# A change to a kernel

A Trainium2 kernel in raw Bass. Each change is traced through the code before it is run; then its result is given, and at the end why.

## The inputs

From the reference program:

~~~python
kernel_name = 'mk_seq_preln_d2_jaxref_r4_7ef2dd'
~~~

The reference program's inputs, by name, type and shape:

~~~text
L0_attn_x: float32 [16, 512, 256]
L0_attn_w_lhs: float32 [1, 1, 256]
L0_attn_w_rhs: float32 [1, 1, 256]
L0_ffn_kernel: bfloat16 [256, 256]
L0_ffn_input_scale: float32 [1]
L0_ffn_kernel_scale: float32 [1]
L0_ffn_bias: bfloat16 [256]
L1_attn_norm_w: float32 [256]
L1_attn_norm_b: float32 [256]
L1_attn_in_proj_w: float32 [1024, 256]
L1_attn_in_proj_b: float32 [1024]
L1_attn_conv_w: float32 [512, 1, 4]
L1_attn_conv_b: float32 [512]
L1_attn_x_proj_w: float32 [32, 512]
L1_attn_x_proj_b: float32 [32]
L1_attn_dt_proj_w: float32 [512, 512]
L1_attn_dt_proj_b: float32 [512]
L1_attn_A_log: float32 [512, 16]
L1_attn_D_param: float32 [512]
L1_attn_out_proj_w: float32 [256, 512]
L1_attn_out_proj_b: float32 [256]
L1_ffn_gate_w: float32 [8, 256]
L1_ffn_experts_gate_up: float32 [8, 704, 256]
L1_ffn_experts_down: float32 [8, 256, 352]
L1_ffn_shared_gate_w: float32 [704, 256]
L1_ffn_shared_up_w: float32 [704, 256]
L1_ffn_shared_down_w: float32 [256, 704]
L1_ffn_shared_expert_gate_w: float32 [1, 256]
~~~

## The kernel

This version passes the check below. Parts that the changes do not touch are left out, as marked.

~~~python
import concourse.bass as bass
from concourse import mybir
from contextlib import ExitStack
NB, T, D = 16, 512, 256
P = 128
TT = T // P
DC = D // P
DI = 512
MC = DI // P
NS = 16
TAPS = 4
E, I, SI = 8, 352, 704
NT = NB * TT
SLOTS_T = NT * 2 + E
# ... lines 15 to 19 left out
u32 = mybir.dt.uint32
# ... lines 21 to 23 left out
class Banks:
    def __init__(self, tensors, full):
        self.tensors, self.full = tensors, full
        self.fills, self.last = [0] * len(full), [None] * len(full)
        self.uses = {}
    def add(self, name, bank, *readers):
        self.uses[name] = (bank, self.fills[bank], self.last[bank], readers)
        self.fills[bank] += 1
        self.last[bank] = name
    def may_fill(self, eng, name, b, done, before):
        bank, _, last, _ = self.uses[name]
        if last:
            for sem, i in self.uses[last][3]:
                done(eng, sem, b, i)
        else:
            for sem, _ in self.uses[self.last[bank]][3]:
                before(eng, sem, b)
    def filled(self, eng, name, b):
        bank, fills = self.uses[name][:2]
        eng.wait_ge(self.full[bank], b * self.fills[bank] + 2 + fills)
    def fill_sem(self, name):
        return self.full[self.uses[name][0]]
    def __getitem__(self, name):
        return self.tensors[self.uses[name][0]]
# ... lines 48 to 53 stand in the diff
    top = ExitStack()
    with top:
        def psb(name, shape, dt=fp32):
            return top.enter_context(nc.sbuf_tensor(name, shape, dt))
        taken = []
        def sem(name):
            taken.append(nc.alloc_semaphore(name=name))
            return taken[-1]
        ident = psb("ident", [P, P])
        identb = psb("identb", [P, P], bf16)
        oh = psb("oh", [P, 2, NT, E])
        topw = psb("topw", [P, NT, 2])
        sharew = psb("sharew", [P, NT])
        banks = [top.enter_context(nc.psum_tensor(f"bank{k}", [P, 512], fp32)) for k in range(8)]
# ... lines 68 to 74 stand in the diff
        def sb(name, shape, dt=fp32):
            return ctx.enter_context(nc.sbuf_tensor(name, shape, dt))
        w_in = sb("w_in", [P, DC, 2 * DI])
        w_dt = sb("w_dt", [P, MC, DI])
        w_x = sb("w_x", [P, MC, 2 * NS])
        w_out = sb("w_out", [P, MC, D])
        w_gate = sb("w_gate", [P, DC, E + 1])
        kern = sb("kern", [P, DC, D], bf16)
        kq = sb("kq", [P, DC, D], bf16)
# ... lines 84 to 86 left out
        fbias = sb("fbias", [P, D], bf16)
# ... lines 88 to 95 left out
        half, eps = sb("half", [P, TT]), sb("eps", [P, TT])
# ... lines 97 to 142 left out
        sems = {}
# ... lines 144 to 150 left out
        def S(name):
            name = PLACE.get(name, (name,))[0]
            if name not in sems:
                sems[name] = sem(name)
            return sems[name]
# ... lines 156 to 172 left out
        def done(eng, name, b, i=None):
# ... lines 174 to 176 left out
            eng.wait_ge(S(name), b * (n * k) + k * (2 + i))
        def before(eng, name, b, i=0):
# ... lines 179 to 182 left out
            eng.wait_ge(S(name), b * (n * k) + k * (1 + i))
        front = Banks(banks[0:3], [sem(f"front_full{k}") for k in range(3)])
        late = Banks(banks[3:4], [sem("late_full")])
        scan = Banks(banks[4:6], [sem(f"scan_full{k}") for k in range(2)])
# ... lines 187 to 230 left out
        w_loaded, a_loaded, zero_ready, xs_zeroed = sem("w_loaded"), sem("a_loaded"), sem("zero_ready"), sem("xs_zeroed")
        waited = sem("waited")
        id_zero, id_ready, iota_ready = sem("id_zero"), sem("id_ready"), sem("iota_ready")
        consts, kq_chain, amat_ready = sem("consts"), sem("kq_chain"), sem("amat_ready")
# ... lines 235 to 243 left out
        def ap(t):
            return t if isinstance(t, bass.AP) else t[tuple(slice(None) for _ in t.shape)]
        def start_at_one(eng, names, bank_sems=()):
            for name in names:
                eng.sem_inc(S(name), UNIT.get(name, 1))
            for s in bank_sems:
                eng.sem_inc(s, 1)
        block = ctx.enter_context(nc.Block())
        @block.sync
        def _(sp_):
# ... lines 254 to 259 left out
            xs_v = xs_d.rearrange("(g p) d -> p g d", p=P)
            for g in range(0, SLOTS_T, 2):
                sp_.dma_start(xs_v[:, g:g + 2, :], zero[:, :].rearrange("p (g d) -> p g d", g=2)).then_inc(xs_zeroed, 16)
            x_v = a["x"].rearrange("b (j p) d -> p (b j) d", p=P)
            x3_v, x4_v = (d.rearrange("(g p) d -> p g d", p=P) for d in (x3_d, x4_d))
            def load(b):
                before(sp_, "base_ready", b)
                sp_.dma_start(x[:, :, :], x_v[:, bass.ds(b * TT, TT), :]).then_inc(S("x_loaded"), 16)
            def rows(b, states):
# ... lines 269 to 272 left out
            def store(b, par):
                done(sp_, "x3_ready", b)
                sp_.dma_start(x3_v[:, bass.ds(b * TT, TT), :], base3[:, par, :, :]).then_inc(S("x3_stored"), 16)
                done(sp_, "x4_ready", b)
                sp_.dma_start(x4_v[:, bass.ds(b * TT, TT), :], x4[:, :, :]).then_inc(S("x4_stored"), 16)
            def turn(b, par, with_late=True, with_front=True):
                if with_front:
                    load(b + 1)
                done(sp_, "b_stored", b)
                rows(b, range(0, NS // 2))
                if with_late:
                    store(b - 1, 1 - par)
                rows(b, range(NS // 2, NS))
# ... lines 286 to 292 left out
            sp_.wait_ge(S("x3_stored"), 16 * (NB + 1))
            sp_.wait_ge(S("x4_stored"), 16 * (NB + 1))
            sp_.wait_ge(xs_zeroed, 16 * (SLOTS_T // 2))
        @block.gpsimd
        def _(pool):
            g = nc.gpsimd
            g.memset(zero[:, :], 0.0).then_inc(zero_ready, 1)
            g.memset(half[:, :], -0.5).then_inc(zero_ready, 1)
            g.memset(eps[:, :], EPS).then_inc(zero_ready, 1)
            g.memset(ident[:, :], 0.0).then_inc(id_zero, 1)
# ... lines 303 to 310 left out
            def rstd_of(b, n, mvn):
                done(pool, f"mv{n}", b)
                g.tensor_tensor(ve[:, mvn, :], mv[:, mvn, :, 1], eps[:, :], ALU.add).then_inc(S(f"ve{n}"), 1)
# ... lines 314 to 364 left out
        def _(act):
# ... lines 366 to 369 left out
            def front_of(b, par):
# ... lines 371 to 389 left out
                for k in range(2):
                    front.filled(act, f"ffn{k}", b)
                    f(yb[:, 2 * k:2 * k + 2, :], front[f"ffn{k}"][:, :].rearrange("p (j d) -> p j d", j=2), ACT.Copy,
                      scale=s_both[:, 0:1]).then_inc(S("yb_ready"), 1)
                yield AT["r4T"]
                for c in range(DC):
                    front.filled(act, f"r4T{c}", b)
                    f(r4T[:, c, :], front[f"r4T{c}"][:, :], ACT.Identity, bias=nb_[:, c:c + 1],
                      scale=nw[:, c:c + 1]).then_inc(S("r4T_ready"), 1)
# ... lines 399 to 447 left out
        def _(dve):
# ... lines 449 to 578 left out
            def late_of(b, par):
                for m in range(MC):
# ... lines 581 to 587 left out
                    v.tensor_tensor(zs[:, par, m, :], y2[:, m % 2, :], zs[:, par, m, :], ALU.mult).then_inc(S("y3_ready"), 1)
                for k in range(2):
# ... lines 590 to 594 left out
                    v.tensor_tensor(x3, late[f"out{k}"][:, :].rearrange("p (j d) -> p j d", j=2), x3, ALU.add).then_inc(S("x3_ready"), 1)
# ... lines 596 to 603 left out
                v.tensor_copy(lg[:, :, :], late["logit"][:, 0:TT * (E + 1)].rearrange("p (t e) -> p t e", e=E + 1)).then_inc(S("lg_ready"), 1)
                done(dve, "lg_ready", b)
                v.tensor_reduce(lmax[:, :], lg[:, :, 0:E], AX.X, ALU.max).then_inc(S("lmax_ready"), 1)
# ... lines 607 to 611 left out
                v.tensor_reduce(lsum[:, :], lexp[:, :, :], AX.X, ALU.add).then_inc(S("lsum_ready"), 1)
# ... lines 613 to 619 left out
                dve.sem_inc(waited, 1)
# ... lines 621 to 624 left out
                dve.sem_inc(waited, 1)
# ... lines 626 to 640 left out
                v.tensor_scalar(sg1[:, :], sg[:, :], 1.0, None, ALU.add).then_inc(S("sg1_ready"), 1)
# ... lines 642 to 644 left out
                v.tensor_copy(sharew[:, bass.ds(b * TT, TT)], sg2[:, :]).then_inc(S("routed"), 1)
            def scans(b, par, streams):
                def add_state(s, t):
                    scan.filled(dve, f"hT{s}.{t}", b)
                    hT, c = scan[f"hT{s}.{t}"], cT[:, par, t, s:s + 1]
                    if s == 0:
                        v.tensor_scalar(acc[:, t, :], hT[:, :], c, None, ALU.mult).then_inc(S("acc_ready"), 1)
                    else:
                        done(dve, "acc_ready", b, (s - 1) * TT + t)
                        v.scalar_tensor_tensor(acc[:, t, :], hT[:, :], c, acc[:, t, :], ALU.mult, ALU.add).then_inc(S("acc_ready"), 1)
# ... lines 655 to 671 left out
        def _(pe):
            mm, tr = nc.tensor.matmul, nc.tensor.transpose
# ... lines 674 to 797 left out
            def scans(b, par, streams):
                def transpose_state(s, t):
                    if t == 0:
                        done(pe, "scan_done", b, s * MC + MC - 1)
                    scan.may_fill(pe, f"hT{s}.{t}", b, done, before)
                    for m in range(MC):
                        last = tr(scan[f"hT{s}.{t}"][:, m * P:(m + 1) * P], h[:, s % 2, m, t * P:(t + 1) * P], ident[:, :])
                    last.then_inc(scan.fill_sem(f"hT{s}.{t}"), 1)
# ... lines 806 to 808 left out
                        for t in ((0, 1), (2,), (3,), ())[m]:
                            transpose_state(s - 1, t)
                    issue(streams, n)
                for t in range(TT):
# ... lines 813 to 819 stand in the diff
            return ctx.enter_context(nc.sbuf_tensor(name, shape, dt))
        def sems(name):
            return [sem(f"{name}{k}") for k in range(2)]
        IC = [(0, 128), (128, 128), (256, 96)]
        SC = [(c * P, min(P, SI - c * P)) for c in range((SI + P - 1) // P)]
        ND = 4
        w_gu = sb("w_gu", [P, E, DC, 2 * I])
        w_dn = sb("w_dn", [P, E, len(IC), D])
        w_su = sb("w_su", [P, DC, 2 * SI])
        w_sd = sb("w_sd", [P, len(SC), D])
        tri = sb("tri", [P, P])
        ones = sb("ones", [P, NT])
# ... lines 832 to 841 left out
        pos = sb("pos", [P, 2, NT], u32)
        tstart = sb("tstart", [1, SLOTS_T])
        eid, eidi = sb("eid", [1, SLOTS_T]), sb("eidi", [1, SLOTS_T], i32)
        idx = sb("idx", [P, ND, 2], u32)
        xrow = sb("xrow", [P, ND, D])
        w_loaded, w_sloaded = sem("ew_loaded"), sem("sw_loaded")
        waited = sem("waited_")
        tri_made, ones_made, tst_made, both_made = sem("tri_made"), sem("ones_made"), sem("tst_made"), sem("both_made")
        counted, chain, pos_ready = sem("counted"), sem("pos_chain"), sem("pos_ready")
        row_in = [sem(f"row_in{k}") for k in range(ND)]
        idx_copied = [sem(f"idx_copied{k}") for k in range(ND)]
        row_free = [sem(f"row_free{k}") for k in range(ND)]
        dispatched = [sem(f"dispatched{k}") for k in range(ND)]
        xe, xeT = sb("xe", [P, 2, D]), sb("xeT", [P, 2, DC, P])
        gt, gg, hh = sb("gt", [P, 2, I]), sb("gg", [P, 2, I]), sb("hh", [P, 2, I])
        hT = sb("hT", [P, 2, len(IC), P])
        ye = sb("ye", [P, 2, D])
# ... lines 859 to 894 stand in the diff
            def _(pool):
                g = nc.gpsimd
                g.memset(tri[:, :], 1.0).then_inc(ones_made, 1)
                g.memset(ones[:, :], 1.0).then_inc(ones_made, 1)
                g.memset(ones_p[:, :], 1.0).then_inc(ones_made, 1)
                pool.wait_ge(ones_made, 3)
                g.affine_select(out=tri[:, :], in_=tri[:, :], compare_op=ALU.is_gt, fill=0.0, base=0,
                                pattern=[[1, P]], channel_multiplier=-1).then_inc(tri_made, 1)
                g.iota(tstart[:, :], pattern=[[P, SLOTS_T]], base=0, channel_multiplier=0,
                       allow_small_or_imprecise_dtypes=True).then_inc(tst_made, 1)
                pool.wait_ge(pos_ready, 1)
                with pool.Fori(0, NT // ND) as t:
                    for k in range(ND):
                        pool.wait_ge(row_in[k], t * 16 + 16)
                        for w in range(2):
                            last = g.tensor_copy(idx[:, k, w:w + 1], pos[:, w, bass.ds(t * ND + k, 1)])
                        last.then_inc(idx_copied[k], 1)
                        pool.wait_ge(idx_copied[k], t + 1)
                        pool.sem_inc(waited, 1)
                        for w in range(2):
                            g.indirect_dma_start(xs_d, bass.IndirectOffsetOnAxis(idx[:, k, w:w + 1], 0), xrow[:, k, :], None)\
                                .then_inc(dispatched[k], 16)
                    for k in range(ND):
                        pool.wait_ge(dispatched[k], t * 32 + 32)
                        pool.sem_inc(row_free[k], 1)
            @block.tensor
            def _(pe):
                pe.wait_ge(both_made, 1)
                pe.wait_ge(tri_made, 1)
# ... lines 924 to 929 stand in the diff
                n = [0]
                def link(ins):
                    n[0] += 1
                    ins.then_inc(chain, 1)
                    dve.wait_ge(chain, n[0])
                v.tensor_tensor(both[:, :, :], oh[:, 0, :, :], oh[:, 1, :, :], ALU.add).then_inc(both_made, 1)
                dve.wait_ge(counted, 2)
                dve.wait_ge(ones_made, 3)
                link(v.tensor_copy(cnt[:, :, :], banks[1][:, :].rearrange("p (t e) -> p t e", e=E)))
                for e in range(E):
                    last = v.tensor_tensor_scan(run[:, :, e], ones[:, :], cnt[:, :, e], 0.0, ALU.mult, ALU.add)
                link(last)
                link(v.tensor_scalar(padf[:, :], run[:, NT - 1, :], float(P - 1), None, ALU.add))
                link(v.tensor_copy(padi[:, :], padf[:, :]))
                link(v.tensor_scalar(padi[:, :], padi[:, :], -P, None, ALU.bitwise_and))
                link(v.tensor_copy(padded[:, :], padi[:, :]))
                link(v.tensor_tensor_scan(ends[:, :], ones[:, 0:E], padded[:, :], 0.0, ALU.mult, ALU.add))
                link(v.tensor_tensor(offs[:, :], ends[:, :], padded[:, :], ALU.subtract))
                link(v.tensor_tensor(slot[:, :, :], run[:, :, :], cnt[:, :, :], ALU.subtract))
                link(v.tensor_tensor(slot[:, :, :], slot[:, :, :], banks[0][:, :].rearrange("p (t e) -> p t e", e=E), ALU.add))
                link(v.tensor_tensor(slot[:, :, :], slot[:, :, :], offs[:, :].unsqueeze(1).broadcast_to([P, NT, E]), ALU.add))
                for w in range(2):
                    link(v.tensor_tensor(prod[:, :, :], slot[:, :, :], oh[:, w, :, :], ALU.mult))
                    link(v.tensor_reduce(posf[:, w, :], prod[:, :, :], AX.X, ALU.add))
                v.tensor_copy(pos[:, :, :], posf[:, :, :]).then_inc(pos_ready, 1)
                dve.wait_ge(tst_made, 1)
                link(v.tensor_scalar(eid[:, :], tstart[:, :], ends[0:1, 0:1], None, ALU.is_ge))
# ... lines 957 to 964 stand in the diff
                for k in range(2):
                    for s in freeing:
                        sp_.sem_inc(s[k], 1)
                    sp_.sem_inc(ye_out[k], 16)
                with sp_.Fori(0, SLOTS_T // 2) as t:
# ... lines 970 to 1023 stand in the diff
            def _(dve):
                v = nc.vector
                with dve.Fori(0, SLOTS_T // 2) as t:
                    for k in range(2):
                        dve.wait_ge(gt_ready[k], t + 2)
                        v.scalar_tensor_tensor(gg[:, k, :], gt[:, k, :], 1.0, banks[2 * k][:, 0:I], ALU.add, ALU.mult)\
                            .then_inc(gg_ready[k], 1)
                        dve.wait_ge(gg_ready[k], t + 2)
# ... lines 1032 to 1148 stand in the diff
           L1_attn_norm_w, L1_attn_norm_b, L1_attn_in_proj_w, L1_attn_in_proj_b, L1_attn_conv_w, L1_attn_conv_b,
           L1_attn_x_proj_w, L1_attn_x_proj_b, L1_attn_dt_proj_w, L1_attn_dt_proj_b, L1_attn_A_log, L1_attn_D_param,
           L1_attn_out_proj_w, L1_attn_out_proj_b, L1_ffn_gate_w, L1_ffn_experts_gate_up, L1_ffn_experts_down,
           L1_ffn_shared_gate_w, L1_ffn_shared_up_w, L1_ffn_shared_down_w, L1_ffn_shared_expert_gate_w):
# ... lines 1153 to 1157 left out
    def column(vec):
        return np.asarray(vec).reshape(-1, P).T
    given = dict(
# ... lines 1161 to 1168 left out
        s_g=t(L1_ffn_shared_gate_w), s_u=t(L1_ffn_shared_up_w), s_dn=t(L1_ffn_shared_down_w))
# ... lines 1170 to 1179 left out
~~~

## The check

Each version is built for the chip and then run in the instruction-level simulator with its race detector on. The run must end, and the outputs must be finite and agree with the reference within bounds. A version can fail by a data race, a semaphore race, a deadlock, NaN or inf, wrong values, a read of memory that it has not written, or a refusal by the build. The simulator fills memory that was never written with NaN and refuses most reads of bytes that still belong to an earlier tile. The race detector takes semaphore waits and drains, with what follows from them, as order. Queue order serves between TensorE's matmuls and transposes, except in the row-tile case below; on another engine it does not order a compute instruction's write after an earlier compute instruction's read, whatever the distance. It also counts as data races, when nothing orders them, two engines on one PSUM bank and 32-partition quadrant, reads included; two matmuls from different row tiles of one tiling mode into one bank and quadrant; and two Pool instructions in which different Q7 cores both read or both write the same 16 partitions, the cores being counted from each operand's start partition. A wait on an engine's compute instruction covers its earlier compute instructions. Most reads of SBUF or PSUM bytes last written under another tensor's name are refused, padding included.

## Change 1, to the kernel above

~~~diff
--- before.py
+++ after.py
@@ -48,6 +48,7 @@
 def build(nc, a, out):
     x3_d = nc.dram_tensor("x3_scratch", (NB * T, D), fp32, kind="Internal").ap()
     x4_d = nc.dram_tensor("x4_scratch", (NB * T, D), fp32, kind="Internal").ap()
+    base_d = nc.dram_tensor("base_scratch", (NB * T, D), fp32, kind="Internal").ap()
     bd = nc.dram_tensor("b_scratch", (NB * NS, T), fp32, kind="Internal").ap()
     xs_d = nc.dram_tensor("slots_in", (SLOTS_T * P, D), fp32, kind="Internal").ap()
     ys_d = nc.dram_tensor("slots_out", (SLOTS_T * P, D), fp32, kind="Internal").ap()
@@ -68,7 +69,7 @@
         layers(nc, sem, a, ident, identb, oh, topw, sharew, banks, x3_d, x4_d, bd, xs_d)
         nc.clear_and_free_semaphores(taken)
         nc.all_engine_barrier()
-        experts(nc, sem, a, out, ident, oh, topw, sharew, banks, x3_d, x4_d, xs_d, ys_d)
+        experts(nc, sem, a, out, ident, oh, topw, sharew, banks, x3_d, x4_d, base_d, xs_d, ys_d)
 def layers(nc, sem, a, ident, identb, oh, topw, sharew, banks, x3_d, x4_d, bd, xs_d):
     ctx = ExitStack()
     with ctx:
@@ -813,7 +814,7 @@
                     transpose_state(NS - 1, t)
                 issue(streams, END - 1)
             turns(pe, scans, front_of, late_of)
-def experts(nc, sem, a, out, ident, oh, topw, sharew, banks, x3_d, x4_d, xs_d, ys_d):
+def experts(nc, sem, a, out, ident, oh, topw, sharew, banks, x3_d, x4_d, base_d, xs_d, ys_d):
     ctx = ExitStack()
     with ctx:
         def sb(name, shape, dt=fp32):
@@ -859,36 +860,58 @@
         xe_in, xe_T, xeT_ready = sems("xe_in"), sems("xe_T"), sems("xeT_ready")
         g_full, u_full, gt_ready, gg_ready, hh_ready = sems("g_full"), sems("u_full"), sems("gt_ready"), sems("gg_ready"), sems("hh_ready")
         h_T, hT_ready, y_full, ye_ready, ye_out = sems("h_T"), sems("hT_ready"), sems("y_full"), sems("ye_ready"), sems("ye_out")
-        xs, x3s, xsT = sb("xs", [P, 2, D]), sb("x3s", [P, 2, D]), sb("xsT", [P, 2, DC, P])
-        sht, shg = sb("sht", [P, 2, len(SC), P]), sb("shg", [P, 2, len(SC), P])
-        shh = sb("shh", [P, 2, len(SC), P])
-        ids = sb("ids", [P, 2, 2], u32)
-        y1s, y2s = sb("y1s", [P, 2, D]), sb("y2s", [P, 2, D])
-        s1, s2, s3, fin = sb("s1", [P, 2, D]), sb("s2", [P, 2, D]), sb("s3", [P, 2, D]), sb("fin", [P, 2, D])
-        rows_in, ids_ready, y1_in, y2_in = sems("rows_in"), sems("ids_ready"), sems("y1_in"), sems("y2_in")
-        xs_T, xsT_ready = sems("xs_T"), sems("xsT_ready")
-        sg_full, sht_ready, shg_ready, su_full, shh_ready, sd_full = (sem(n) for n in (
-            "sg_full", "sht_ready", "shg_ready", "su_full", "shh_ready", "sd_full"))
-        s1_ready, s2_ready, s3_ready, fin_ready, stored = (sems(n) for n in (
-            "s1_ready", "s2_ready", "s3_ready", "fin_ready", "stored"))
+        xs, x3s, xsT = sb("xs", [P, 2, D]), sb("x3s", [P, 2, 2, D]), sb("xsT", [P, 2, 2, DC, P])
+        sht, shg = sb("sht", [P, len(SC), 2, P]), sb("shg", [P, len(SC), 2, P])
+        shh = sb("shh", [P, 2, len(SC), 2, P])
+        sbase = sb("sbase", [P, 2, D])
+        xs_in = sems("xs_in")
+        xs_T, xsT_ready, sg_full, sht_ready, shg_ready, su_full, shh_ready, sd_full, sbase_ready, sbase_out = (sem(n) for n in (
+            "xs_T", "xsT_ready", "sg_full", "sht_ready", "shg_ready", "su_full", "shh_ready", "sd_full", "sbase_ready", "sbase_out"))
+        ids = sb("ids", [P, ND, 2], u32)
+        bse, y1s, y2s, s1, fin = (sb(n, [P, ND, D]) for n in ("bse", "y1s", "y2s", "s1", "fin"))
+        ids_ready, base_in, y1_in, y2_in, s1_ready, fin_ready, stored = (
+            [sem(f"{n}{k}") for k in range(ND)] for n in ("ids_ready", "base_in", "y1_in", "y2_in", "s1_ready", "fin_ready", "stored"))
+        PAIRS = NT // 2
+        x3_v, x4_v, base_v = (d.rearrange("(g p) d -> p g d", p=P) for d in (x3_d, x4_d, base_d))
+        def pair_turns(eng, first, turn, last):
+            first()
+            with eng.Fori(0, PAIRS // 2 - 1) as t:
+                turn(t * 2 + 1, 1, t)
+                turn(t * 2 + 2, 0, t + 1)
+            last()
+        PIECES = [(j, 0, P, 2) for j in range(len(SC) // 2 - 1)] + [(len(SC) // 2 - 1, 0, P, 1), (len(SC) // 2 - 1, 1, SC[-1][1], 1)]
+        def piece(buf, j, at, rows, n):
+            return buf[0:rows, 2 * j + at:2 * j + at + n, :, :].rearrange("p n k t -> p (n k t)")
+        def in_bank(bank, at, rows, n):
+            return bank[0:rows, at * 2 * P:(at + n) * 2 * P]
         with nc.Block() as block:
             @block.sync
             def _(sp_):
+                for half, name in enumerate(("s_g", "s_u")):
+                    sp_.dma_start(w_su[:, :, half * SI:(half + 1) * SI], a[name].rearrange("(c p) n -> p c n", p=P)).then_inc(w_sloaded, 16)
+                for k, (at, size) in enumerate(SC):
+                    sp_.dma_start(w_sd[0:size, k, :], a["s_dn"][at:at + size, :]).then_inc(w_sloaded, 16)
                 gu_v = a["e_gu"].rearrange("e (c p) n -> e p c n", p=P)
                 for e in range(E):
                     sp_.dma_start(w_gu[:, e, :, :], gu_v[e, :, :, :]).then_inc(w_loaded, 16)
                     for k, (at, size) in enumerate(IC):
                         sp_.dma_start(w_dn[0:size, e, k, :], a["e_dn"][e, at:at + size, :]).then_inc(w_loaded, 16)
-                for half, name in enumerate(("s_g", "s_u")):
-                    sp_.dma_start(w_su[:, :, half * SI:(half + 1) * SI], a[name].rearrange("(c p) n -> p c n", p=P)).then_inc(w_sloaded, 16)
-                for k, (at, size) in enumerate(SC):
-                    sp_.dma_start(w_sd[0:size, k, :], a["s_dn"][at:at + size, :]).then_inc(w_sloaded, 16)
                 for k in range(ND):
                     sp_.sem_inc(row_free[k], 1)
+                for s in (xs_T, xsT_ready, shg_ready, shh_ready):
+                    sp_.sem_inc(s, 1)
+                sp_.sem_inc(sbase_ready, 2)
+                sp_.sem_inc(sbase_out, 16)
                 with sp_.Fori(0, NT // ND) as t:
-                    for k in range(ND):
-                        sp_.wait_ge(row_free[k], t + 1)
-                        sp_.dma_start(xrow[:, k, :], x4_d[bass.ds((t * ND + k) * P, P), :]).then_inc(row_in[k], 16)
+                    for q in range(2):
+                        for k in (2 * q, 2 * q + 1):
+                            sp_.wait_ge(row_free[k], t + 1)
+                            sp_.dma_start(xrow[:, k, :], x4_d[bass.ds((t * ND + k) * P, P), :]).then_inc(row_in[k], 16)
+                        p = t * 2 + q
+                        sp_.wait_ge(xs_T, p + 1)
+                        sp_.dma_start(xs[:, :, :], x4_v[:, bass.ds(p * 2, 2), :]).then_inc(xs_in[q], 16)
+                        sp_.wait_ge(sbase_ready, p + 1)
+                        sp_.dma_start(x3s[:, q, :, :], x3_v[:, bass.ds(p * 2, 2), :]).then_inc(xs_in[q], 16)
                 sp_.wait_ge(w_loaded, 16 * E * (1 + len(IC)))
                 sp_.wait_ge(w_sloaded, 16 * (2 + len(SC)))
             @block.gpsimd
@@ -924,6 +947,77 @@
                 bf = both[:, :, :].rearrange("p t e -> p (t e)")
                 nc.tensor.matmul(banks[0][:, :], tri[:, :], bf, start=True, stop=True).then_inc(counted, 1)
                 nc.tensor.matmul(banks[1][:, :], ones_p[:, :], bf, start=True, stop=True).then_inc(counted, 1)
+                mm, tr = nc.tensor.matmul, nc.tensor.transpose
+                pe.wait_ge(w_sloaded, 16 * (2 + len(SC)))
+                pe.wait_ge(pos_ready, 1)
+                def rows_in(p, par, i):
+                    pe.wait_ge(xs_in[par], i * 32 + 32)
+                    pe.wait_ge(xsT_ready, p + 1)
+                    for k in range(2):
+                        for c in range(DC):
+                            last = tr(banks[6][:, (k * DC + c) * P:(k * DC + c + 1) * P], xs[:, k, c * P:(c + 1) * P], ident[:, :])
+                    last.then_inc(xs_T, 1)
+                def gate_up(p, par):
+                    pe.wait_ge(xsT_ready, p + 2)
+                    for half, full, read in ((0, sg_full, shg_ready), (1, su_full, shh_ready)):
+                        pe.wait_ge(read, p + 1)
+                        for n, (at, size) in enumerate(SC):
+                            for c in range(DC):
+                                last = mm(banks[half * 3 + n // 2][0:size, (n % 2) * 2 * P:(n % 2 + 1) * 2 * P],
+                                          w_su[:, c, half * SI + at:half * SI + at + size],
+                                          xsT[:, par, :, c, :], start=c == 0, stop=c == DC - 1)
+                            if n % 2:
+                                last.then_inc(full, 1)
+                def down(p, par):
+                    pe.wait_ge(shh_ready, p + 2)
+                    pe.wait_ge(sbase_ready, p + 2)
+                    for k in range(2):
+                        for n, (at, size) in enumerate(SC):
+                            last = mm(banks[7][:, k * D:(k + 1) * D], shh[0:size, par, n, k, :], w_sd[0:size, n, :],
+                                      start=n == 0, stop=n == len(SC) - 1)
+                    last.then_inc(sd_full, 1)
+                def first():
+                    rows_in(0, 0, 0)
+                    gate_up(0, 0)
+                    rows_in(1, 1, 0)
+                def turn(p, par, i):
+                    gate_up(p, par)
+                    rows_in(p + 1, 1 - par, i + par)
+                    down(p - 1, 1 - par)
+                def last_():
+                    gate_up(PAIRS - 1, 1)
+                    down(PAIRS - 2, 0)
+                    down(PAIRS - 1, 1)
+                pair_turns(pe, first, turn, last_)
+            @block.scalar
+            def _(act):
+                f = nc.scalar.activation
+                def gate(p):
+                    for j, at, rows, n in PIECES:
+                        act.wait_ge(sg_full, p * 3 + j + 1)
+                        last = f(piece(sht, j, at, rows, n), in_bank(banks[j], at, rows, n), ACT.Tanh, scale=0.5)
+                        if at or n == 2:
+                            last.then_inc(sht_ready, 1)
+                def rows_in(p, par):
+                    act.wait_ge(xs_T, p + 2)
+                    f(xsT[:, par, :, :, :], banks[6][:, :].rearrange("p (k c t) -> p k c t", k=2, c=DC), ACT.Copy).then_inc(xsT_ready, 1)
+                def store(p):
+                    act.wait_ge(sbase_ready, p + 3)
+                    act.dma_start(base_v[:, bass.ds(p * 2, 2), :], sbase[:, :, :]).then_inc(sbase_out, 16)
+                def first():
+                    rows_in(0, 0)
+                    gate(0)
+                    rows_in(1, 1)
+                def turn(p, par, i):
+                    gate(p)
+                    rows_in(p + 1, 1 - par)
+                    store(p - 1)
+                def last_():
+                    gate(PAIRS - 1)
+                    store(PAIRS - 2)
+                    store(PAIRS - 1)
+                pair_turns(act, first, turn, last_)
+                act.wait_ge(sbase_out, 16 * (PAIRS + 1))
             @block.vector
             def _(dve):
                 v = nc.vector
@@ -957,8 +1051,38 @@
                 for e in range(1, E - 1):
                     link(v.scalar_tensor_tensor(eid[:, :], tstart[:, :], ends[0:1, e:e + 1], eid[:, :], ALU.is_ge, ALU.add))
                 link(v.tensor_copy(eidi[:, :], eid[:, :]))
+                def hidden(p, par):
+                    dve.wait_ge(shh_ready, p + 1)
+                    for j, at, rows, n in PIECES:
+                        dve.wait_ge(sht_ready, p * 3 + j + 1)
+                        last = v.scalar_tensor_tensor(piece(shg, j, at, rows, n), piece(sht, j, at, rows, n), 1.0,
+                                                      in_bank(banks[j], at, rows, n), ALU.add, ALU.mult)
+                    last.then_inc(shg_ready, 1)
+                    dve.wait_ge(shg_ready, p + 2)
+                    for j, at, rows, n in PIECES:
+                        dve.wait_ge(su_full, p * 3 + j + 1)
+                        last = v.scalar_tensor_tensor(piece(shh[:, par], j, at, rows, n), piece(shg, j, at, rows, n), 0.5,
+                                                      in_bank(banks[3 + j], at, rows, n), ALU.mult, ALU.mult)
+                    last.then_inc(shh_ready, 1)
+                def base(p, par, i):
+                    dve.wait_ge(sd_full, p + 1)
+                    dve.wait_ge(xs_in[par], i * 32 + 32)
+                    dve.wait_ge(sbase_out, p * 16 + 16)
+                    for k in range(2):
+                        last = v.scalar_tensor_tensor(sbase[:, k, :], banks[7][:, k * D:(k + 1) * D], sharew[:, bass.ds(p * 2 + k, 1)],
+                                                      x3s[:, par, k, :], ALU.mult, ALU.add)
+                    last.then_inc(sbase_ready, 1)
+                def first():
+                    hidden(0, 0)
+                def turn(p, par, i):
+                    hidden(p, par)
+                    base(p - 1, 1 - par, i if par else i - 1)
+                def last_():
+                    hidden(PAIRS - 1, 1)
+                    base(PAIRS - 2, 0, PAIRS // 2 - 1)
+                    base(PAIRS - 1, 1, PAIRS // 2 - 1)
+                pair_turns(dve, first, turn, last_)
         freeing = (xeT_ready, gg_ready, hh_ready, hT_ready, ye_ready, xe_T, h_T, y_full, gt_ready)
-        xs_v, ys_v = (d.rearrange("(g p) d -> g p d", p=P) for d in (xs_d, ys_d))
         with nc.Block() as block:
             @block.sync
             def _(sp_):
@@ -970,54 +1094,99 @@
                     for k in range(2):
                         sp_.wait_ge(xe_T[k], t + 1)
                         sp_.dma_start(xe[:, k, :], xs_d[bass.ds((t * 2 + k) * P, P), :]).then_inc(xe_in[k], 16)
+            def expert_turns(eng, first, turn, last):
+                first()
+                with eng.Fori(0, SLOTS_T // 2 - 1) as t:
+                    turn(here=(1, t), after=(0, t + 1), behind=(0, t))
+                    turn(here=(0, t + 1), after=(1, t + 1), behind=(1, t))
+                last()
+            LAST = SLOTS_T // 2 - 1
             @block.tensor
             def _(pe):
                 mm, tr = nc.tensor.matmul, nc.tensor.transpose
-                with pe.Fori(0, SLOTS_T // 2) as t:
-                    for k in range(2):
-                        e = pe.value_load(eidi[0:1, bass.ds(t * 2 + k, 1)], min_val=0, max_val=E - 1)
-                        pe.wait_ge(xe_in[k], t * 16 + 16)
-                        pe.wait_ge(ye_ready[k], t + 1)
+                def expert_of(k, i):
+                    return pe.value_load(eidi[0:1, bass.ds(i * 2 + k, 1)], min_val=0, max_val=E - 1)
+                def rows_in(k, i):
+                    pe.wait_ge(xe_in[k], i * 16 + 16)
+                    pe.wait_ge(ye_ready[k], i + 1)
+                    for c in range(DC):
+                        last = tr(banks[4 + k][:, c * P:(c + 1) * P], xe[:, k, c * P:(c + 1) * P], ident[:, :])
+                    last.then_inc(xe_T[k], 1)
+                def gate_up(k, i):
+                    e = expert_of(k, i)
+                    pe.wait_ge(xeT_ready[k], i + 2)
+                    pe.wait_ge(hh_ready[k], i + 1)
+                    for half, full in ((0, g_full), (1, u_full)):
                         for c in range(DC):
-                            last = tr(banks[4 + k][:, c * P:(c + 1) * P], xe[:, k, c * P:(c + 1) * P], ident[:, :])
-                        last.then_inc(xe_T[k], 1)
-                        pe.wait_ge(xeT_ready[k], t + 2)
-                        pe.wait_ge(hh_ready[k], t + 1)
-                        for half, full in ((0, g_full), (1, u_full)):
-                            for c in range(DC):
-                                last = mm(banks[2 * k + half][:, 0:I], xeT[:, k, c, :],
-                                          w_gu[:, bass.ds(e, 1), c, half * I:(half + 1) * I].rearrange("p a n -> p (a n)"),
-                                          start=c == 0, stop=c == DC - 1)
-                            last.then_inc(full[k], 1)
-                        pe.wait_ge(hh_ready[k], t + 2)
-                        pe.wait_ge(hT_ready[k], t + 1)
-                        for n, (at, size) in enumerate(IC):
-                            last = tr(banks[6 + k][0:size, n * P:(n + 1) * P], hh[:, k, at:at + size], ident[:, :])
-                        last.then_inc(h_T[k], 1)
-                        pe.wait_ge(hT_ready[k], t + 2)
-                        for n, (at, size) in enumerate(IC):
-                            last = mm(banks[4 + k][:, 0:D], hT[0:size, k, n, :],
-                                      w_dn[0:size, bass.ds(e, 1), n, :].rearrange("p a n -> p (a n)"),
-                                      start=n == 0, stop=n == len(IC) - 1)
-                        last.then_inc(y_full[k], 1)
+                            last = mm(banks[2 * k + half][:, 0:I], xeT[:, k, c, :],
+                                      w_gu[:, bass.ds(e, 1), c, half * I:(half + 1) * I].rearrange("p a n -> p (a n)"),
+                                      start=c == 0, stop=c == DC - 1)
+                        last.then_inc(full[k], 1)
+                def hidden(k, i):
+                    pe.wait_ge(hh_ready[k], i + 2)
+                    pe.wait_ge(hT_ready[k], i + 1)
+                    for n, (at, size) in enumerate(IC):
+                        last = tr(banks[6 + k][0:size, n * P:(n + 1) * P], hh[:, k, at:at + size], ident[:, :])
+                    last.then_inc(h_T[k], 1)
+                def down(k, i):
+                    e = expert_of(k, i)
+                    pe.wait_ge(hT_ready[k], i + 2)
+                    for n, (at, size) in enumerate(IC):
+                        last = mm(banks[4 + k][:, 0:D], hT[0:size, k, n, :],
+                                  w_dn[0:size, bass.ds(e, 1), n, :].rearrange("p a n -> p (a n)"),
+                                  start=n == 0, stop=n == len(IC) - 1)
+                    last.then_inc(y_full[k], 1)
+                def first():
+                    rows_in(0, 0)
+                    gate_up(0, 0)
+                    rows_in(1, 0)
+                def turn(here, after, behind):
+                    gate_up(*here)
+                    hidden(*behind)
+                    down(*behind)
+                    rows_in(*after)
+                def last():
+                    gate_up(1, LAST)
+                    hidden(0, LAST)
+                    down(0, LAST)
+                    hidden(1, LAST)
+                    down(1, LAST)
+                expert_turns(pe, first, turn, last)
             @block.scalar
             def _(act):
                 f = nc.scalar.activation
-                with act.Fori(0, SLOTS_T // 2) as t:
-                    for k in range(2):
-                        act.wait_ge(xe_T[k], t + 2)
-                        f(xeT[:, k, :, :], banks[4 + k][:, 0:D].rearrange("p (c n) -> p c n", c=DC), ACT.Copy)\
-                            .then_inc(xeT_ready[k], 1)
-                        act.wait_ge(g_full[k], t + 1)
-                        f(gt[:, k, :], banks[2 * k][:, 0:I], ACT.Tanh, scale=0.5).then_inc(gt_ready[k], 1)
-                        act.wait_ge(h_T[k], t + 2)
-                        f(hT[:, k, 0:2, :], banks[6 + k][:, 0:2 * P].rearrange("p (c n) -> p c n", c=2), ACT.Copy)
-                        f(hT[0:IC[2][1], k, 2, :], banks[6 + k][0:IC[2][1], 2 * P:3 * P], ACT.Copy).then_inc(hT_ready[k], 1)
-                        act.wait_ge(y_full[k], t + 2)
-                        act.wait_ge(ye_out[k], t * 16 + 16)
-                        f(ye[:, k, :], banks[4 + k][:, 0:D], ACT.Copy).then_inc(ye_ready[k], 1)
-                        act.wait_ge(ye_ready[k], t + 2)
-                        act.dma_start(ys_d[bass.ds((t * 2 + k) * P, P), :], ye[:, k, :]).then_inc(ye_out[k], 16)
+                def rows_in(k, i):
+                    act.wait_ge(xe_T[k], i + 2)
+                    f(xeT[:, k, :, :], banks[4 + k][:, 0:D].rearrange("p (c n) -> p c n", c=DC), ACT.Copy).then_inc(xeT_ready[k], 1)
+                def gate(k, i):
+                    act.wait_ge(g_full[k], i + 1)
+                    f(gt[:, k, :], banks[2 * k][:, 0:I], ACT.Tanh, scale=0.5).then_inc(gt_ready[k], 1)
+                def hidden(k, i):
+                    act.wait_ge(h_T[k], i + 2)
+                    f(hT[:, k, 0:2, :], banks[6 + k][:, 0:2 * P].rearrange("p (c n) -> p c n", c=2), ACT.Copy)
+                    f(hT[0:IC[2][1], k, 2, :], banks[6 + k][0:IC[2][1], 2 * P:3 * P], ACT.Copy).then_inc(hT_ready[k], 1)
+                def result(k, i):
+                    act.wait_ge(y_full[k], i + 2)
+                    act.wait_ge(ye_out[k], i * 16 + 16)
+                    f(ye[:, k, :], banks[4 + k][:, 0:D], ACT.Copy).then_inc(ye_ready[k], 1)
+                    act.wait_ge(ye_ready[k], i + 2)
+                    act.dma_start(ys_d[bass.ds((i * 2 + k) * P, P), :], ye[:, k, :]).then_inc(ye_out[k], 16)
+                def first():
+                    rows_in(0, 0)
+                    gate(0, 0)
+                    rows_in(1, 0)
+                def turn(here, after, behind):
+                    hidden(*behind)
+                    gate(*here)
+                    result(*behind)
+                    rows_in(*after)
+                def last():
+                    hidden(0, LAST)
+                    gate(1, LAST)
+                    result(0, LAST)
+                    hidden(1, LAST)
+                    result(1, LAST)
+                expert_turns(act, first, turn, last)
                 for k in range(2):
                     act.wait_ge(ye_out[k], 16 + 16 * (SLOTS_T // 2))
             @block.vector
@@ -1032,117 +1201,54 @@
                         dve.wait_ge(u_full[k], t + 1)
                         v.scalar_tensor_tensor(hh[:, k, :], gg[:, k, :], 0.5, banks[2 * k + 1][:, 0:I], ALU.mult, ALU.mult)\
                             .then_inc(hh_ready[k], 1)
-        shared_freeing = (xs_T, xsT_ready, s1_ready, s2_ready, s3_ready, fin_ready, ids_ready)
         flat = out.rearrange("b t d -> (b t) d")
         with nc.Block() as block:
             @block.sync
             def _(sp_):
-                for k in range(2):
-                    for s in shared_freeing:
+                for k in range(ND):
+                    for s in (s1_ready, fin_ready, ids_ready):
                         sp_.sem_inc(s[k], 1)
                     sp_.sem_inc(stored[k], 16)
-                for s in (sht_ready, shg_ready, shh_ready):
-                    sp_.sem_inc(s, 1)
-                with sp_.Fori(0, NT // 2) as t:
-                    for k in range(2):
-                        sp_.wait_ge(xs_T[k], t + 1)
-                        sp_.wait_ge(fin_ready[k], t + 1)
-                        sp_.dma_start(xs[:, k, :], x4_d[bass.ds((t * 2 + k) * P, P), :]).then_inc(rows_in[k], 16)
-                        sp_.dma_start(x3s[:, k, :], x3_d[bass.ds((t * 2 + k) * P, P), :]).then_inc(rows_in[k], 16)
+                with sp_.Fori(0, NT // ND) as t:
+                    for k in range(ND):
+                        sp_.wait_ge(s1_ready[k], t + 1)
+                        sp_.dma_start(bse[:, k, :], base_d[bass.ds((t * ND + k) * P, P), :]).then_inc(base_in[k], 16)
             @block.gpsimd
             def _(pool):
                 g = nc.gpsimd
-                with pool.Fori(0, NT // 2) as t:
-                    for k in range(2):
-                        pool.wait_ge(s3_ready[k], t + 1)
+                with pool.Fori(0, NT // ND) as t:
+                    for k in range(ND):
+                        pool.wait_ge(fin_ready[k], t + 1)
                         for w in range(2):
-                            last = g.tensor_copy(ids[:, k, w:w + 1], pos[:, w, bass.ds(t * 2 + k, 1)])
+                            last = g.tensor_copy(ids[:, k, w:w + 1], pos[:, w, bass.ds(t * ND + k, 1)])
                         last.then_inc(ids_ready[k], 1)
                         pool.wait_ge(ids_ready[k], t + 2)
                         pool.sem_inc(waited, 1)
                         for w, (ys, s) in enumerate(((y1s, y1_in), (y2s, y2_in))):
                             g.indirect_dma_start(ys[:, k, :], None, ys_d, bass.IndirectOffsetOnAxis(ids[:, k, w:w + 1], 0))\
                                 .then_inc(s[k], 16)
-            @block.tensor
-            def _(pe):
-                mm, tr = nc.tensor.matmul, nc.tensor.transpose
-                with pe.Fori(0, NT // 2) as t:
-                    for k in range(2):
-                        pe.wait_ge(rows_in[k], t * 32 + 32)
-                        pe.wait_ge(s3_ready[k], t + 1)
-                        for c in range(DC):
-                            last = tr(banks[6 + k][:, c * P:(c + 1) * P], xs[:, k, c * P:(c + 1) * P], ident[:, :])
-                        last.then_inc(xs_T[k], 1)
-                    for k in range(2):
-                        pe.wait_ge(xsT_ready[k], t + 2)
-                    for half, full in ((0, sg_full), (1, su_full)):
-                        for n, (at, size) in enumerate(SC):
-                            if n % 2 == 0:
-                                pe.wait_ge(shh_ready, t + 1)
-                            for c in range(DC):
-                                last = mm(banks[half * 3 + n // 2][0:size, (n % 2) * 2 * P:(n % 2 + 1) * 2 * P],
-                                          w_su[:, c, half * SI + at:half * SI + at + size],
-                                          xsT[:, :, c, :], start=c == 0, stop=c == DC - 1)
-                        last.then_inc(full, 1)
-                    pe.wait_ge(shh_ready, t + 2)
-                    for k in range(2):
-                        for n, (at, size) in enumerate(SC):
-                            last = mm(banks[6 + k][:, 0:D], shh[0:size, k, n, :], w_sd[0:size, n, :],
-                                      start=n == 0, stop=n == len(SC) - 1)
-                    last.then_inc(sd_full, 1)
-            def chunk(buf, n):
-                return buf[0:SC[n][1], :, n, :]
-            @block.scalar
-            def _(act):
-                f = nc.scalar.activation
-                with act.Fori(0, NT // 2) as t:
-                    for k in range(2):
-                        act.wait_ge(xs_T[k], t + 2)
-                        f(xsT[:, k, :, :], banks[6 + k][:, 0:D].rearrange("p (c n) -> p c n", c=DC), ACT.Copy)\
-                            .then_inc(xsT_ready[k], 1)
-                    act.wait_ge(sg_full, t + 1)
-                    for n, (at, size) in enumerate(SC):
-                        last = f(chunk(sht, n), banks[n // 2][0:size, (n % 2) * 2 * P:(n % 2 + 1) * 2 * P].rearrange("p (k n) -> p k n", k=2),
-                                 ACT.Tanh, scale=0.5)
-                    last.then_inc(sht_ready, 1)
-                    for k in range(2):
-                        act.wait_ge(fin_ready[k], t + 2)
-                        act.dma_start(flat[bass.ds((t * 2 + k) * P, P), :], fin[:, k, :]).then_inc(stored[k], 16)
-                for k in range(2):
-                    act.wait_ge(stored[k], 16 + 16 * (NT // 2))
             @block.vector
             def _(dve):
                 v = nc.vector
-                with dve.Fori(0, NT // 2) as t:
-                    dve.wait_ge(sht_ready, t + 2)
-                    for n, (at, size) in enumerate(SC):
-                        last = v.scalar_tensor_tensor(chunk(shg, n), chunk(sht, n), 1.0,
-                                                      banks[n // 2][0:size, (n % 2) * 2 * P:(n % 2 + 1) * 2 * P].rearrange("p (k n) -> p k n", k=2),
-                                                      ALU.add, ALU.mult)
-                    last.then_inc(shg_ready, 1)
-                    dve.wait_ge(shg_ready, t + 2)
-                    dve.wait_ge(su_full, t + 1)
-                    for n, (at, size) in enumerate(SC):
-                        last = v.scalar_tensor_tensor(chunk(shh, n), chunk(shg, n), 0.5,
-                                                      banks[3 + n // 2][0:size, (n % 2) * 2 * P:(n % 2 + 1) * 2 * P].rearrange("p (k n) -> p k n", k=2),
-                                                      ALU.mult, ALU.mult)
-                    last.then_inc(shh_ready, 1)
-                    for k in range(2):
+                with dve.Fori(0, NT // ND) as t:
+                    for k in range(ND):
+                        dve.wait_ge(base_in[k], t * 16 + 16)
                         dve.wait_ge(y1_in[k], t * 16 + 16)
-                        dve.wait_ge(rows_in[k], t * 32 + 32)
-                        v.scalar_tensor_tensor(s1[:, k, :], y1s[:, k, :], wcol(topw, t * 2 + k, 0), x3s[:, k, :], ALU.mult, ALU.add)\
+                        v.scalar_tensor_tensor(s1[:, k, :], y1s[:, k, :], wcol(topw, t * ND + k, 0), bse[:, k, :], ALU.mult, ALU.add)\
                             .then_inc(s1_ready[k], 1)
                         dve.wait_ge(s1_ready[k], t + 2)
                         dve.wait_ge(y2_in[k], t * 16 + 16)
-                        v.scalar_tensor_tensor(s2[:, k, :], y2s[:, k, :], wcol(topw, t * 2 + k, 1), s1[:, k, :], ALU.mult, ALU.add)\
-                            .then_inc(s2_ready[k], 1)
-                    dve.wait_ge(sd_full, t + 1)
-                    for k in range(2):
-                        v.tensor_scalar(s3[:, k, :], banks[6 + k][:, 0:D], sharew[:, bass.ds(t * 2 + k, 1)], None, ALU.mult)\
-                            .then_inc(s3_ready[k], 1)
-                        dve.wait_ge(s3_ready[k], t + 2)
                         dve.wait_ge(stored[k], t * 16 + 16)
-                        v.tensor_tensor(fin[:, k, :], s3[:, k, :], s2[:, k, :], ALU.add).then_inc(fin_ready[k], 1)
+                        v.scalar_tensor_tensor(fin[:, k, :], y2s[:, k, :], wcol(topw, t * ND + k, 1), s1[:, k, :], ALU.mult, ALU.add)\
+                            .then_inc(fin_ready[k], 1)
+            @block.scalar
+            def _(act):
+                with act.Fori(0, NT // ND) as t:
+                    for k in range(ND):
+                        act.wait_ge(fin_ready[k], t + 2)
+                        act.dma_start(flat[bass.ds((t * ND + k) * P, P), :], fin[:, k, :]).then_inc(stored[k], 16)
+                for k in range(ND):
+                    act.wait_ge(stored[k], 16 + 16 * (NT // ND))
 def wcol(topw, i, w):
     return topw[:, bass.ds(i, 1), w:w + 1].rearrange("p a b -> p (a b)")
 def kernel(L0_attn_x, L0_attn_w_lhs, L0_attn_w_rhs, L0_ffn_kernel, L0_ffn_input_scale, L0_ffn_kernel_scale, L0_ffn_bias,
~~~

### Trace

1. Hunks in order.
- `base_d` DRAM scratch is added, and `experts` takes it.
- Buffers: `xs` becomes one pair buffer. `x3s`, `xsT` and `shh` get a pair parity, `sht`/`shg` are relaid, and `sbase` is new. `bse`, `y1s`, `y2s`, `s1`, `fin`, `ids` become ND deep.
- Semaphores `xs_in`, `sbase_ready`, `sbase_out`, `base_in` are new; `pair_turns`, `PIECES`, `piece`, `in_bank` are new helpers.
- Dispatch block: SP loads shared weights first, gives starting increments, and loads `xs` and `x3s` per pair. PE, Act and DVE run the shared expert on banks 0-7.
- Expert block: PE and Act are reordered into `expert_turns`.
- Final block: the shared work is removed; it now reads `base_d` and sums.

2. Space. The replaced buffers held 2+2+2+6+6+6+4+8 = 36 KiB per partition. The new ones hold `xs` 2, `x3s` 4, `xsT` 4, `sht` 6, `shg` 6, `shh` 12, `sbase` 2 and five times 4, so 56 KiB. The large weights are `w_gu` 44, `w_dn` 24, `w_su` 11 and `w_sd` 6 KiB. With the other printed buffers (about 27 KiB) and roughly 14 KiB assumed for the unprinted small ones, the sum is near 182 KiB against the roughly 208 KiB usable. The margin is well over 5 KiB.

3. Shapes. SI is 704, so SC has six chunks, the last of 64 rows. `PIECES` is (0,0,128,2), (1,0,128,2), (2,0,128,1), (2,1,64,1). `piece(sht, 2, 1, 64, 1)` covers chunk 5, 256 elements, and `in_bank` gives columns 256:512. The matmul output is 256 columns and `xsT[:, par, :, c, :]` is [128,2,128], also 256. The operands agree. `down` puts two 256-column groups in bank 7; k=1's `start` comes after k=0's group is complete, so clearing the bank's bits harms nothing.

4. Do the first matmuls of `gate_up` overwrite banks 0 and 1 while DVE still reads the counts? PE has `pe.wait_ge(pos_ready, 1)`, and that increment sits on the copy after the last reader of bank 0. Covered.

5. Starting values: SP gives `xs_T`, `xsT_ready`, `shg_ready`, `shh_ready` 1 each, `sbase_ready` 2 and `sbase_out` 16. Could PE's increment of `xs_T` overtake SP's? PE first waits for `xs_in[0]` at 32, whose DMAs SP issues after those increments. DVE's `hidden(0)` waits `shh_ready` 1, which SP gives after `shg_ready`. Both are ordered.

6. First pair. SP, t=0, q=0, p=0: `row_free` is 1, `xs_T`≥1 holds, the load of `xs` is issued; `sbase_ready`≥1 holds, `x3s[:,0]` is loaded. `xs_in[0]` reaches 32. PE `rows_in(0,0,0)` waits 32, writes bank 6, and `xs_T` becomes 2. Act copies, `xsT_ready` becomes 2. `gate_up(0,0)` waits `xsT_ready`≥2, `shg_ready`≥1, `shh_ready`≥1. All hold.

7. Second pair. SP, q=1, p=1: `xs_T`≥2 holds, `sbase_ready`≥2 holds on the starting 2. `xs_in[1]` reaches 32. PE `rows_in(1,1,0)` waits `xs_in[1]`≥32 and `xsT_ready`≥2, and `xs_T` becomes 3. Act `rows_in(1,1)` makes `xsT_ready` 3. DVE `hidden(0,0)` makes `shg_ready` 2 and `shh_ready` 2.

8. Do ACT and DVE meet in a bank here? Act reads bank j after `sg_full`≥j+1; DVE reads it after `sht_ready`≥j+1, which is counted on Act's last piece of that bank. PE refills gate banks only after `shg_ready`≥p+1. No conflict on this stretch.

9. First loop trip of PE: `turn(1, 1, 0)`. `gate_up(1,1)` waits `xsT_ready`≥3, `shg_ready`≥2, `shh_ready`≥2; it proceeds. Next is `rows_in(p + 1, 1 - par, i + par)`, which is `rows_in(2, 0, 1)`. It waits `xs_in[0]`≥1*32+32 = 64. What brings that to 64? SP's p=2 (t=1, q=0) must issue both DMAs, each giving 16.

10. SP at p=2: `row_free[0]`≥2 and `row_free[1]`≥2 come from Pool, which depends on t=0's `row_in` and `pos_ready` only, so they arrive. `xs_T`≥3 holds from step 7. The `xs` load brings `xs_in[0]` to 48. Then `sp_.wait_ge(sbase_ready, p + 1)` asks for 3. The value is 2, the starting increment. The only other increment is `last.then_inc(sbase_ready, 1)` in DVE's `base`.

11. Can `base(0, 0, 0)` run? It waits `dve.wait_ge(sd_full, p + 1)`, so `sd_full`≥1. That comes only from `last.then_inc(sd_full, 1)` in PE's `down(0, 0)`. In `turn(1, 1, 0)` the order is `gate_up(p, par)`, `rows_in(p + 1, 1 - par, i + par)`, `down(p - 1, 1 - par)`. PE is held in `rows_in(2, 0, 1)` ahead of `down(0, 0)`. Waits on one engine's stream are taken in program order, so `down` is not reached.

12. Is there a way out of the cycle? PE waits for `xs_in[0]` 64, held at 48; SP waits for `sbase_ready` 3, held at 2; DVE waits for `sd_full` 1, held at 0; PE owes it. Act finishes `gate(1)`, then waits `xs_T`≥4, which `rows_in(2)` owes. Pool ends up waiting for `row_in` that the stopped SP owes. No other line increments these three semaphores. The general form: the x3s load for pair p+1 needs `base(p-1)`, while `rows_in(p+1)` precedes `down(p-1)`.

13. The remaining places, briefly. `store` waits `sbase_ready`≥p+3, right for base p. `base` waits `sbase_out`≥16p+16, so `sbase` has one store in flight. In the expert block, bank 4+k alternates between `rows_in` and `down`, guarded by `xeT_ready`, `hT_ready` and `ye_ready`. In the final block `bse` is reused after `s1_ready`. None of this can be reached before the stop.

14. Weighing: the cycle forms in the first trip of the pair loop on every schedule, since it depends on counts and program order only. No race or illegal operand was found before it. The version is expected to hang, with SP, PE and DVE waiting on each other.

Verdict before the run: it deadlocks (chance of passing: 3 in 100).

### Result

The version deadlocked.

~~~text
DeadlockException: Deadlock detected!
simulate(): machine quiescent with 6 timeline(s) still parked — deadlock:
  Core 0: SP waits for DVE, DVE waits for PE, PE waits for SP.
  The program has branches, so an instruction said to be still to come may never run.
  Core 0: SP is stuck at I-9183 (DMACopy, kernel.py:914): sbase_ready (Sem162) is 2 and must be >= 3. DVE I-9796 (TensorScalarPtr, kernel.py:1072) would add 1, but comes 5 instructions after I-10915, where DVE is stuck; 3 more instructions would add to it.
  Core 0: DVE is stuck at I-10915 (FusedRegOps, just before kernel.py:1072): sd_full (Sem161) is 0 and must be >= 1. PE I-9456 (Matmult, kernel.py:976) would add 1, but comes 17 instructions after I-9438, where PE is stuck; 3 more instructions would add to it.
  Core 0: PE is stuck at I-9438 (EventSemaphore, just before kernel.py:958): xs_in0 (Sem152) is 48 and must be >= 64. SP I-9181 (DMACopy, kernel.py:912) adds 16 on each pass of its loop, and SP is stuck in that loop at I-9183; 1 more instruction would add to it.
  Core 0: PL is stuck at I-10902 (FusedRegOps, just before kernel.py:933): row_in2 (Sem112) is 16 and must be >= 32. SP I-9193 (DMACopy, kernel.py:909) adds 16 on each pass of its loop, and SP is stuck in that loop at I-9183.
  Core 0: ACT is stuck at I-9605 (Activation, kernel.py:1003): xs_T (Sem154) is 3 and must be >= 4. PE I-9442 (Matmult, kernel.py:958) would add 1, but comes 4 instructions after I-9438, where PE is stuck; 1 more instruction would add to it.
~~~

## Trying a fix

Steps 9 to 12 found it: `xs_in0` 48 of 64, `sbase_ready` 2 of 3 and `sd_full` 0 of 1 are that cycle. The counts protect real reuse, so a repair must put PE's `down(p - 1)` ahead of `rows_in(p + 1)`; `gate_up(p)` stays first.

~~~diff
--- before.py
+++ after.py
@@ -983,6 +983,6 @@
                 def turn(p, par, i):
                     gate_up(p, par)
+                    down(p - 1, 1 - par)
                     rows_in(p + 1, 1 - par, i + par)
-                    down(p - 1, 1 - par)
                 def last_():
                     gate_up(PAIRS - 1, 1)
~~~

`down(0, 0)` needs `shh_ready` 2 and `sbase_ready` 2, both reachable, so `base` runs and SP can load `x3s` for pair 2. In general `base(p - 1)` also needs `store(p - 2)`, which Act issued one turn earlier. Bank 7 and both `shh` halves stay guarded, and no count or space changes. The risk is a fault in the expert or final block that the hang hid; recounting their waits shows none. Chance of passing: 88 in 100.

The patched version passed the check.

The run confirms that PE's new order ends the hang and that the later blocks pass; it was not run on a chip. The patch cures the cycle but adds more order than needed. "a repair must put PE's `down(p - 1)`" first is false: a separate semaphore for `x3s` would also do, since `rows_in` reads only `xs`. Given up is transposing pair p+1 before `down(p - 1)`; those transposes still await `base(p - 1)`.

## Why change 1 failed

One semaphore counts two loads, and a wait on their total waits for both. `rows_in` reads only `xs`, yet its wait inherits what the `x3s` load waits for: the output of an earlier pair. Before the change both loads also shared a semaphore, but PE issued each turn's down matmuls before it waited for the next turn's rows.

The patched order restores that. `down(p - 1)` waits only for `hidden(p - 1)` and `base(p - 2)`, neither of which needs `rows_in(p + 1)`.

The deciding rule comes from the code's counts and program order. On a chip the same waits cannot be met, so it would hang too. The debugging page of the Trainium skill names unsatisfiable semaphore waits as a cause of hangs (no chip run).

The trace in hindsight. The forecast was right, by the real cause. Steps 9 to 12 decided it. Step 12's ACT wait for `xs_T` 4 and the stalled Pool also match the message.

Step 2 is false in "about 27 KiB": the other printed buffers add up to about 29.6 KiB, so its total is near 185 rather than 182 KiB. That still fits, but 14 KiB of it was a guess at unprinted buffers. The build went through, which settles the space doubt.

The patched version keeps the layouts, the bank assignment and the later blocks that steps 3, 4, 8 and 13 cleared, and it passed the check. Only the order of two PE calls in `turn` differs.

To carry over. When a software-pipelined loop puts the next pair's input stage ahead of the previous pair's output stage, check that none of the loads which the semaphore awaited by the input stage counts on to reach its total waits for that later output. Where one does, putting the output stage first breaks the cycle; so does a semaphore of its own for that load, if the input stage does not read it and the loads that it does read are issued ahead of the wait which holds that load.
